# A change to a kernel

A Trainium2 kernel in raw Bass. Each change is traced through the code before it is run; then its result is given, and at the end why.

## The inputs

From the reference program:

~~~python
kernel_name = 'mk_perceiver_d1_seqx_r2_924c67'
~~~

The reference program's inputs, by name, type and shape:

~~~text
x: float32 [16, 128, 512]
ctx_1024: float32 [16, 2048, 512]
L0_xattn_wq: float32 [512, 512]
L0_xattn_bq: float32 [512]
L0_xattn_wk: float32 [512, 512]
L0_xattn_bk: float32 [512]
L0_xattn_wv: float32 [512, 512]
L0_xattn_bv: float32 [512]
L0_xattn_wo: float32 [512, 512]
L0_xattn_bo: float32 [512]
L0_attn_ln1_scale: float32 [512]
L0_attn_ln1_bias: float32 [512]
L0_attn_wq: float32 [512, 16, 32]
L0_attn_wk: float32 [512, 16, 32]
L0_attn_wv: float32 [512, 16, 32]
L0_attn_wo: float32 [16, 32, 512]
L0_attn_ln2_scale: float32 [512]
L0_attn_ln2_bias: float32 [512]
L0_attn_w1: float32 [512, 2048]
L0_attn_b1: float32 [2048]
L0_attn_w2: float32 [2048, 512]
L0_attn_b2: float32 [512]
L0_ffn_w_gate: float32 [1408, 512]
L0_ffn_w_up: float32 [1408, 512]
L0_ffn_w_down: float32 [512, 1408]
~~~

## The kernel

This version passes the check below. Parts that the changes do not touch are left out, as marked.

~~~python
import numpy as np
import concourse.bass as bass
from concourse import mybir
from contextlib import ExitStack
F32 = mybir.dt.float32
F32R = mybir.dt.float32r
ACT = mybir.ActivationFunctionType
ALU = mybir.AluOpType
AX = mybir.AxisListType
P = 128
B, S, D = 16, 128, 512
KEYS = 2048
NH, DH = 16, 32
DC = D // P
HG = P // DH
KC = 512
NKC = KEYS // KC
KT = KEYS // P
TPC = KC // P
MT = 4
START = 1
LOW = 15.25
CUTS = ((0, 0), (0, 1), (1, 0))
class Scope:
    def __init__(self, nc, stack, tag):
        self.nc, self.stack, self.tag, self.sems = nc, stack, tag, []
        stack.callback(lambda: nc.clear_and_free_semaphores(self.sems))
    def sb(self, name, shape, dtype=F32):
        return self.stack.enter_context(self.nc.sbuf_tensor(f"{self.tag}_{name}", shape, dtype))
    def at(self, name, shape, dtype, kb):
        return self.nc.alloc_sbuf_tensor_at(name, shape, dtype, offset=int((LOW + kb) * 1024))
    def ps(self, name, shape):
        return self.stack.enter_context(self.nc.psum_tensor(f"{self.tag}_{name}", shape, F32))
    def sem(self, name):
        self.sems.append(self.nc.alloc_semaphore(f"{self.tag}_{name}"))
        return self.sems[-1]
    def block(self):
# ... lines 38 to 45 stand in the diff
def split_matmul(pe, out, lhs, rhs, first=True, last=True):
    for n, (a, b) in enumerate(CUTS):
        mm = pe.matmul(out, lhs[a], rhs[b], start=first and n == 0, stop=last and n == 2)
    return mm
NORM_LINKS = 6
def norm_stats(dve, src, st, eps, chain, before, var_ready):
    dve.bn_stats(st[:, 0:6], src).then_inc(chain, 1)
    dve.wait_ge(chain, before + 1)
    halves = st[:, 0:6].rearrange("p (e k) -> p k e", e=2)
    dve.tensor_reduce(st[:, 6:8], halves[:, 1:3], AX.X, ALU.add).then_inc(chain, 1)
    dve.tensor_tensor(st[:, 10:11], st[:, 1:2], st[:, 4:5], ALU.subtract).then_inc(chain, 1)
    dve.wait_ge(chain, before + 3)
    dve.tensor_scalar(st[:, 8:9], st[:, 6:7], 0.5, None, ALU.mult).then_inc(chain, 1)
    dve.tensor_scalar(st[:, 7:8], st[:, 7:8], 1.0 / D, eps, ALU.mult, ALU.add).then_inc(chain, 1)
    dve.tensor_scalar(st[:, 10:11], st[:, 10:11], st[:, 10:11], 0.25, ALU.mult, ALU.mult).then_inc(chain, 1)
    dve.wait_ge(chain, before + 6)
    dve.tensor_tensor(st[:, 9:10], st[:, 7:8], st[:, 10:11], ALU.add).then_inc(var_ready, 1)
class Stage:
    pass
def q_stage(nc, sc, bank, x, wq, bq, q_all, id_t, raw):
    scale = float(DH) ** -0.5
    NM = B // MT
# ... lines 68 to 74 left out
    st = sc.at("q_st", [P, MT, 12], F32, 203.25)
    rstd = sc.at("q_rstd", [P, MT], F32, 203.5)
    half = sc.at("q_half", [P, MT], F32, 203.625)
# ... lines 78 to 80 left out
    w_loaded, b_loaded = sc.sem("q_w_loaded"), sc.sem("q_b_loaded")
    w_hi, w_ready, bias_ready = sc.sem("q_w_hi"), sc.sem("q_w_ready"), sc.sem("q_bias")
    chain, var_ready, rstd_ready, y_ready = sc.sem("q_chain"), sc.sem("q_var"), sc.sem("q_rstd"), sc.sem("q_y_ready")
    turned, yT_hi, yT_ready = sc.sem("q_turned"), sc.sem("q_yT_hi"), sc.sem("q_yT_ready")
    projected, q_ready, half_set = sc.sem("q_projected"), sc.sem("q_ready"), sc.sem("q_half_set")
    stored = [sc.sem(f"q_stored{k}") for k in range(2)]
    x_v = x.rearrange("(m j) p d -> m p j d", j=MT)
    q_v = q_all.rearrange("(m j) g p s -> m g p j s", j=MT)
    def load_x(sp, m):
        await_count(sp, y_ready, m * MT)
        for j in range(MT):
            sp.dma_start(x_t[:, j], x_v[m][:, j]).then_inc(x_loaded[j], 16)
    def load_weights(sp):
        sp.dma_start(raw[:], wq).then_inc(w_loaded, 16)
        sp.dma_start(b_t[:], bq).then_inc(b_loaded, 16)
    def store(sp, m):
        for g in range(DC):
            sp.wait_ge(q_ready, START + m * DC + (g + 1))
            sp.dma_start(q_v[m][g], q_out[:, g % 2]).then_inc(stored[g % 2], 16)
    def await_stored(eng, m):
        for k in range(2):
            eng.wait_ge(stored[k], START + 32 * (m + 1))
    def set_half(pool):
# ... lines 104 to 111 stand in the diff
            act.activation(w[0][:, c], raw[:, c], ACT.Copy).then_inc(w_hi, 1)
        act.wait_ge(b_loaded, START + 16)
        act.mul(bs_t[:], b_t[:], scale).then_inc(bias_ready, 1)
        act.wait_ge(bias_ready, START + 1)
    def turned_hi(act, m):
        for j in range(MT):
            act.wait_ge(turned, START + m * MT + (j + 1))
            act.activation(yT[0][:, :, j * S:(j + 1) * S], tr[:, j].rearrange("p (c s) -> p c s", c=DC),
                           ACT.Copy).then_inc(yT_hi, 1)
    def scaled_out(act, m):
        for g in range(DC):
            act.wait_ge(projected, START + m * DC + (g + 1))
            if m or g >= 2:
                act.wait_ge(stored[g % 2], START + m * 32 + 16 * (g // 2))
# ... lines 126 to 138 stand in the diff
        for c in range(DC):
            dve.wait_ge(w_hi, START + c + 1)
            dve.tensor_tensor(w[1][:, c], raw[:, c], w[0][:, c].bitcast(F32), ALU.subtract).then_inc(w_ready, 1)
    def turned_lo(dve, m):
        for j in range(MT):
            dve.wait_ge(yT_hi, START + m * MT + (j + 1))
            hi = yT[0][:, :, j * S:(j + 1) * S]
            dve.tensor_tensor(yT[1][:, :, j * S:(j + 1) * S], tr[:, j].rearrange("p (c s) -> p c s", c=DC),
                              hi.bitcast(F32), ALU.subtract).then_inc(yT_ready, 1)
    def turn(pe, m):
        for j in range(MT):
            pe.wait_ge(y_ready, START + m * MT + (j + 1))
            for c in range(DC):
                t = pe.transpose(tr[:, j, c * P:(c + 1) * P], y_t[:, j, c * P:(c + 1) * P], id_t[:])
            t.then_inc(turned, 1)
    def project(pe, m):
        pe.wait_ge(yT_ready, START + m * MT + MT)
        pe.wait_ge(w_ready, START + DC)
        for g in range(DC):
            await_count(pe, q_ready, m * DC + g - 1)
            for c in range(DC):
                mm = split_matmul(pe, pr[:, g % 2], [k[:, c, g * P:(g + 1) * P] for k in w],
                                  [k[:, c] for k in yT], c == 0, c == DC - 1)
            mm.then_inc(projected, 1)
    def await_out(pe):
# ... lines 164 to 169 stand in the diff
    q.turn, q.project, q.await_out, q.yT_ready = turn, project, await_out, yT_ready
    return q
def await_count(eng, sem, value):
    if not isinstance(value, int) or value > 0:
        eng.wait_ge(sem, START + value)
PRODUCT_ORDER = (2, 3, 0, 1)
UNROLL = 4
class Tile:
    def __init__(self, n, k):
        self.n, self.k = n, k
    def back(self, d):
        return Tile(self.n + (self.k - d) // UNROLL, (self.k - d) % UNROLL)
    def count(self, per=1, plus=0):
        return self.n * (UNROLL * per) + (self.k * per + plus)
    def ring(self, n):
        return self.k % n
    def exists(self):
        return not isinstance(self.n, int) or 0 <= self.n < B // UNROLL
def pipeline(nc, eng, step, depth, first=0):
    for k in range(first, UNROLL):
        step(Tile(0, k))
    with looped(nc, eng, 1, B // UNROLL) as n:
# ... lines 192 to 195 left out
def self_stage(nc, sc, banks, att, x, wo, bo, ln1, w_qkv, wo2, ln2, resid, y2, id_t, ones):
    eps_k = 0.001
    weights = (wo, *w_qkv, wo2)
    w_t = [[sc.at(f"s_w{n}_{k}", [P, DC, D], F32R, kb + 8 * k) for k in range(2)]
# ... lines 200 to 204 left out
    half = sc.at("s_half", [P, 1], F32, 205.5)
    st = sc.at("s_st", [P, 3, 12], F32, 205.625)
    rstd = sc.at("s_rstd", [P, 3], F32, 205.875)
# ... lines 208 to 229 left out
    w_hi, w_ready, rows_loaded = sc.sem("s_w_hi"), sc.sem("s_w_ready"), sc.sem("s_rows")
# ... lines 231 to 237 left out
    rstd_ready = [sc.sem(f"s_rstd{k}") for k in range(3)]
# ... lines 239 to 249 left out
    def load_weights(sp, n):
        await_count(sp, w_ready, n - 1)
# ... lines 252 to 259 left out
        await_count(sp, attT_lo, s.count(plus=-1))
        sp.dma_start(att_t[:, s.ring(2)], att_v[s.n][s.k]).then_inc(att_loaded[s.ring(2)], 16)
        await_count(sp, xbo_ready, s.count(plus=-1))
        sp.dma_start(x_t[:, s.ring(2)], x_v[s.n][s.k]).then_inc(x_loaded[s.ring(2)], 16)
    def sync(sp):
# ... lines 265 to 273 left out
        pipeline(nc, sp, step, 4, first=2)
# ... lines 275 to 277 left out
    def constants(pool):
        pool.memset(half[:], -0.5).then_inc(set_up, 1)
# ... lines 280 to 283 left out
    def rsqrt(pool, k, s):
        pool.wait_ge(var[k], START + s.count(plus=1))
        pool.tensor_tensor(rstd[:, k:k + 1], st[:, k, 9:10], half[:], ALU.pow).then_inc(rstd_ready[k], 1)
# ... lines 287 to 308 left out
    def gpsimd(pool):
        pipeline(nc, pool, lambda s: pool_step(pool, s), 3, first=1)
# ... lines 311 to 336 left out
    def scalar(act):
# ... lines 338 to 343 left out
        pipeline(nc, act, step, 3, first=2)
    def stats(dve, k, src, s):
        norm_stats(dve, src, st[:, k], 1e-5 if k == 0 else 1e-6, linked[k], START + s.count(NORM_LINKS), var[k])
    def normalise(dve, k, dst, src, s, done):
        dve.wait_ge(rstd_ready[k], START + s.count(plus=1))
        dve.tensor_scalar(dst, src, st[:, k, 8:9], rstd[:, k:k + 1], ALU.subtract, ALU.mult).then_inc(done, 1)
    def weights_lo(dve, n):
        dve.wait_ge(w_hi, START + n + 1)
        dve.tensor_tensor(w_t[n][1][:], w_raw[:, n % 2], w_t[n][0][:].bitcast(F32), ALU.subtract).then_inc(w_ready, 1)
# ... lines 353 to 419 left out
    def vector(dve):
# ... lines 421 to 426 left out
        pipeline(nc, dve, step, 3, first=2)
    def transposes(pe, dst, src, done):
        for c in range(DC):
            mm = pe.transpose(dst[:, c * P:(c + 1) * P], src[:, c * P:(c + 1) * P], id_t[:])
        mm.then_inc(done, 1)
    def query_keys(pe, e, first):
        for g in range(DC):
            cols = slice(g * P, (g + 1) * P)
            for j in PRODUCT_ORDER[first:first + 2]:
# ... lines 436 to 439 left out
    def product(pe, dst, lhs, n, e, done):
        w = w_t[n]
        if isinstance(e.n, int) and e.n == 0 and e.k == 0:
            pe.wait_ge(w_ready, START + n + 1)
# ... lines 444 to 469 left out
    def tensor(pe):
# ... lines 471 to 521 left out
        pipeline(nc, pe, step, 3, first=2)
# ... lines 523 to 531 left out
def attention_phase(nc, x, wq, bq, ctx, wk, bk, wv, bv, ident, wo, bo, ln1, w_qkv, wo2, ln2,
                    q_all, attT, resid, y2):
    NS = NKC * DC
    ADDS = NS - DC
    LAST = B - 1
    def items(s):
        if s < DC:
            return [("k", 0, s)]
        c, half = divmod(s - DC, DC)
        if half < 2:
            return [("v", c, 2 * half), ("v", c, 2 * half + 1)]
        return [("k", c + 1, 2 * half - 4), ("k", c + 1, 2 * half - 3)]
    with ExitStack() as stack:
        sc = Scope(nc, stack, "a")
# ... lines 546 to 548 left out
        probsT = sc.at("x_probsT", [P, 2, HG, TPC, S], F32, 65)
# ... lines 550 to 557 left out
        id_t = sc.at("x_id", [P, P], F32, 105)
        shift_in = sc.at("x_shift_in", [P, P], F32, 105.5)
        shift = sc.at("x_shift", [P, S], F32R, 106)
        maxima = sc.at("x_maxima", [P, NKC, NH], F32, 106.5)
# ... lines 562 to 573 left out
        loaded, w_hi, w_ready, set_up = sc.sem("x_loaded"), sc.sem("x_w_hi"), sc.sem("x_w_ready"), sc.sem("x_set_up")
        wk_loaded, wv_loaded, id_loaded = sc.sem("x_wk_loaded"), sc.sem("x_wv_loaded"), sc.sem("x_id_loaded")
# ... lines 576 to 582 left out
        turned, shift_ready = sc.sem("x_turned"), sc.sem("x_shift_ready")
        scored, exped, pv_done = sc.sem("x_scored"), sc.sem("x_exped"), sc.sem("x_pv_done")
        paired, summed, added, den_done = sc.sem("x_paired"), sc.sem("x_summed"), sc.sem("x_added"), sc.sem("x_den_done")
        recip_ready, normed, out_ready, stored = (
            sc.sem("x_recip_ready"), sc.sem("x_normed"), sc.sem("x_out_ready"), sc.sem("x_stored"))
        q = q_stage(nc, sc, bank, x, wq, bq, q_all, id_t, raw[2])
        late = self_stage(nc, sc, bank, attT, x, wo, bo, ln1, w_qkv, wo2, ln2, resid, y2, id_t, ones)
        FIRST, SECOND = Tile(0, 0), Tile(0, 1)
        def rows(j):
            return slice(j * DH, (j + 1) * DH)
        def cols(n, m):
            return slice(n * m, (n + 1) * m)
        def add_up(eng, i, s):
            eng.wait_ge(exped, START + i * NS + (s + 1))
            eng.wait_ge(summed, START + i * NS + s)
            eng.tensor_tensor(pairs[:], probsT[:, s % 2, :, 0:2], probsT[:, s % 2, :, 2:4], ALU.add).then_inc(paired, 1)
            eng.wait_ge(paired, START + i * NS + (s + 1))
            if s < DC:
                eng.wait_ge(den_done, START + i)
                eng.tensor_tensor(total[:, s], pairs[:, :, 0], pairs[:, :, 1], ALU.add).then_inc(summed, 1)
            else:
                eng.wait_ge(added, START + i * ADDS + (s - DC))
                eng.tensor_tensor(part[:], pairs[:, :, 0], pairs[:, :, 1], ALU.add).then_inc(summed, 1)
                eng.wait_ge(summed, START + i * NS + (s + 1))
                eng.tensor_tensor(total[:, s % DC], total[:, s % DC], part[:], ALU.add).then_inc(added, 1)
        block = sc.block()
        @block.sync
        def _(sp):
            def load_ctx(n, c):
                await_count(sp, ctx_ready, n * NKC + c)
                sp.dma_start(ctx_raw[:], ctx[n][c]).then_inc(ctx_loaded, 16)
            def load_q_max(n):
                await_count(sp, m_done, n * NS)
                sp.dma_start(q_max[:], q_all[n].rearrange("g p s -> p g s")).then_inc(q_max_loaded, 16)
            def load_q(i):
                await_count(sp, scored, i * NS)
                sp.dma_start(q_t[:], q_all[i].rearrange("g p s -> p g s")).then_inc(q_loaded, 16)
            def store(i):
                sp.wait_ge(out_ready, START + (i + 1))
                sp.dma_start(attT[i], out_t[:]).then_inc(stored, 16)
            def macro(i, ahead=True):
                load_ctx(i + 1, 1)
                load_q_max(i + 1)
                load_ctx(i + 1, 2)
                load_ctx(i + 1, 3)
                if ahead:
                    load_ctx(i + 2, 0)
# ... lines 630 to 637 stand in the diff
                q.store(sp, m)
                if m == 0:
                    q.await_stored(sp, 0)
                    load_q_max(0)
                    load_q(0)
                if m + 2 < B // MT:
                    q.load_x(sp, m + 2)
                if m + 1 < NKC:
                    load_ctx(0, m + 1)
            load_ctx(1, 0)
            q.await_stored(sp, B // MT - 1)
            with looped(nc, sp, 0, B - 2) as i:
                macro(i)
            macro(B - 2, ahead=False)
            sp.wait_ge(v_done, START + B * KT)
            sp.wait_ge(stored, START + 16 * LAST)
            late.load_weights(sp, 0)
            late.load_tile(sp, FIRST)
            late.load_first_rows(sp)
            late.load_weights(sp, 1)
            late.load_tile(sp, SECOND)
            late.load_weights(sp, 2)
# ... lines 660 to 665 left out
        @block.gpsimd
        def _(pool):
            def split_ctx(n, c):
                pool.wait_ge(ctx_loaded, START + (n * NKC + c + 1) * 16)
                await_count(pool, v_done, n * KT + (c - 1) * TPC)
                pool.tensor_tensor(ctx_t[0][:, c % 2], ctx_raw[:], one[:].to_broadcast([P, DC, KC]),
                                   ALU.mult).then_inc(ctx_hi, 1)
                pool.wait_ge(ctx_hi, START + n * NKC + (c + 1))
                pool.tensor_tensor(ctx_t[1][:, c % 2], ctx_raw[:], ctx_t[0][:, c % 2].bitcast(F32),
                                   ALU.subtract).then_inc(ctx_ready, 1)
            def add_bias(i):
                pool.wait_ge(normed, START + (i + 1))
                pool.wait_ge(stored, START + i * 16)
                pool.tensor_tensor(out_t[:].rearrange("p (g s) -> p g s", g=DC),
                                   recip[:].rearrange("p (g s) -> p g s", g=DC),
                                   bv_t[:].rearrange("p (g o) -> p g o", o=1).to_broadcast([P, DC, S]),
                                   ALU.add).then_inc(out_ready, 1)
            def macro(i, ahead=True):
                for s in range(NS):
                    add_up(pool, i, s)
                    if s in (1, 5, 9):
                        split_ctx(i + 1, (s + 3) // 4)
                    if ahead and s == 13:
                        split_ctx(i + 2, 0)
                add_bias(i)
            q.set_half(pool)
            pool.memset(one[:], 1.0).then_inc(set_up, 1)
            pool.memset(ones[:], 1.0).then_inc(set_up, 1)
            pool.memset(shift_in[:], 0.0).then_inc(set_up, 1)
            late.constants(pool)
# ... lines 696 to 701 stand in the diff
            q.await_stored(pool, B // MT - 1)
            with looped(nc, pool, 0, B - 2) as i:
                macro(i)
            macro(B - 2, ahead=False)
            pool.wait_ge(late.rows_loaded, START + 48)
            pool.wait_ge(scored, START + B * NS)
            late.pool_step(pool, FIRST)
            add_bias(LAST)
            pool.wait_ge(late.rows_loaded, START + 80)
            late.gpsimd(pool)
        @block.scalar
        def _(act):
            def item(n, kind, c, t):
                if kind == "k":
                    act.wait_ge(k_done, START + n * NS + (c * DC + t + 1))
                    act.activation(k_t[:, t, cols(c, KC)], proj[:, t % 2], ACT.Identity,
                                   bias=bk_t[:, t:t + 1]).then_inc(k_ready, 1)
                else:
                    act.wait_ge(v_done, START + n * KT + (c * TPC + t + 1))
                    act.activation(v_t[:, c * TPC + t, :], proj[:, t % 2], ACT.Copy).then_inc(v_ready, 1)
            def exp(i, s):
                act.wait_ge(scored, START + i * NS + (s + 1))
                act.wait_ge(pv_done, START + i * NS + max(s - 1, 0))
                act.wait_ge(paired, START + i * NS + max(s - 1, 0))
                act.activation(probsT[:, s % 2].rearrange("p j t s -> p (j t s)"),
                               scores.rearrange("p j n -> p (j n)"), ACT.Exp).then_inc(exped, 1)
            def copy_shift(n):
                act.wait_ge(turned, START + (n + 1))
                act.activation(shift[:], scores[:, 0, 0:S], ACT.Copy).then_inc(shift_ready, 1)
            def macro(i):
                copy_shift(i)
                item(i, "v", NKC - 1, TPC - 1)
                for s in range(NS):
                    exp(i, s)
                    for it in items(s):
# ... lines 737 to 742 stand in the diff
            act.dma_start(bv_t[:], bv).then_inc(loaded, 16)
            q.weights_hi(act)
            q.turned_hi(act, 0)
            for n, (sem, w) in enumerate(((wk_loaded, wk_t), (wv_loaded, wv_t))):
                act.wait_ge(sem, START + 16)
                act.activation(w[0][:], raw[n][:], ACT.Copy).then_inc(w_hi, 1)
            act.wait_ge(loaded, START + 32)
            q.scaled_out(act, 0)
            for c in range(NKC):
                for g in range(DC):
                    item(0, "k", c, g)
                if c:
                    q.scaled_out(act, c)
                for v in range(TPC if c < NKC - 1 else TPC - 1):
                    item(0, "v", c, v)
                if c < NKC - 1:
                    q.turned_hi(act, c + 1)
            with looped(nc, act, 0, LAST) as i:
                macro(i)
            copy_shift(LAST)
            item(LAST, "v", NKC - 1, TPC - 1)
# ... lines 764 to 772 left out
        @block.vector
        def _(dve):
# ... lines 775 to 804 left out
            for n, w in enumerate((wk_t, wv_t)):
                dve.wait_ge(w_hi, START + n + 1)
                dve.tensor_tensor(w[1][:], raw[n][:], w[0][:].bitcast(F32), ALU.subtract).then_inc(w_ready, 1)
            dve.wait_ge(id_loaded, START + 16)
            for g in range(DC):
                dve.tensor_reduce(pick_col[:, g:g + 1], id_t[:].rearrange("p (j r) -> p j r", r=DH)[:, :, 2 * g:2 * g + 2],
# ... lines 811 to 814 left out
            for c in range(NKC):
                if c < NKC - 1:
# ... lines 817 to 819 left out
                if c < NKC - 1:
# ... lines 821 to 834 left out
        @block.tensor
        def _(pe):
            def item(n, kind, c, t):
                if kind == "k":
                    if t == 0:
                        pe.wait_ge(ctx_ready, START + n * NKC + (c + 1))
                    if t >= 2:
                        pe.wait_ge(k_ready, START + n * NS + (c * DC + t - 1))
                    else:
                        await_count(pe, v_ready, n * KT + ((c - 1) * TPC + t + 3))
                    for d in range(DC):
                        mm = split_matmul(pe, proj[:, t % 2], [w[:, d, cols(t, P)] for w in wk_t],
                                          [x[:, c % 2, d] for x in ctx_t], d == 0, d == DC - 1)
                    mm.then_inc(k_done, 1)
                else:
                    if t >= 2:
                        pe.wait_ge(v_ready, START + n * KT + (c * TPC + t - 1))
                    else:
                        pe.wait_ge(k_ready, START + n * NS + (c * DC + t + 3))
                    for d in range(DC):
                        if (c, t, d) == (NKC - 1, TPC - 1, DC - 1):
                            turn(n)
                        mm = split_matmul(pe, proj[:, t % 2], [x[:, c % 2, d, cols(t, P)] for x in ctx_t],
                                          [w[:, d] for w in wv_t], d == 0, d == DC - 1)
                    mm.then_inc(v_done, 1)
# ... lines 860 to 867 left out
            def score(i, s):
# ... lines 869 to 872 left out
                for j in range(HG):
                    pe.matmul(scores[:, j], pick[rows(j), g],
                              shift[rows(j)].rearrange("p (o s) -> p o s", o=1).to_broadcast([DH, TPC, S]),
                              start=True, stop=False)
                for t in range(TPC):
                    for j in range(HG):
                        mm = pe.matmul(scores[:, j, cols(t, S)], k_t[rows(j), g, cols(c * TPC + t, P)],
                                       q_t[rows(j), g], start=False, stop=t == TPC - 1)
                mm.then_inc(scored, 1)
            def weigh(i, s):
# ... lines 883 to 886 left out
                if g == 0:
                    pe.wait_ge(v_ready, START + i * KT + (c + 1) * TPC)
                for t in range(TPC):
                    for j in range(HG):
                        mm = pe.matmul(acc[rows(j), g], v_t[:, c * TPC + t, cols(g * HG + j, DH)], probsT[:, s % 2, j, t],
                                       start=s == 0 and t == 0, stop=s == NS - 1 and t == TPC - 1)
# ... lines 893 to 899 left out
            def turn(n):
                pe.wait_ge(shift_cols, START + 2 * n + 2)
                pe.transpose(scores[:, 0, 0:P], shift_in[:], id_t[:]).then_inc(turned, 1)
            def macro(i):
                item(i, "v", NKC - 1, TPC - 1)
                for s in range(NS):
# ... lines 906 to 913 left out
                    for it in todo[:1]:
                        item(i + 1, *it)
                    if s >= DC:
                        pe.wait_ge(exped, START + i * NS + (s + 1))
                        top(i + 1, s - DC)
                    for it in todo[1:]:
                        item(i + 1, *it)
                weigh(i, NS - 1)
                for v in range(TPC):
                    m = NS - DC + v
                    pe.wait_ge(maxed, START + (i + 1) * NS + m)
                    top(i + 1, m)
                    if v < TPC - 1:
                        item(i + 1, "v", NKC - 1, v)
                denominators(i)
            pe.wait_ge(id_loaded, START + 16)
            q.turn(pe, 0)
            q.project(pe, 0)
            pe.wait_ge(w_ready, START + 2)
            pe.wait_ge(picked, START + 2 * DC)
            pe.wait_ge(set_up, START + 3)
            for c in range(NKC):
                for g in range(DC):
                    item(0, "k", c, g)
# ... lines 938 to 949 stand in the diff
            q.await_out(pe)
            with looped(nc, pe, 0, LAST) as i:
                macro(i)
            item(LAST, "v", NKC - 1, TPC - 1)
            for s in range(NS):
                if s:
                    pe.wait_ge(exped, START + LAST * NS + s)
                score(LAST, s)
                if s:
                    weigh(LAST, s - 1)
                if s == 10:
                    pe.wait_ge(v_ready, START + B * KT)
                    late.input_product(pe, FIRST)
            weigh(LAST, NS - 1)
            denominators(LAST)
            late.tensor(pe)
HID = 2048
FT = HID // P
FF = 1408
BLOCK = 16
WCOLS = 3 * FF * D // P
# ... lines 971 to 1008 left out
def mlp_phase(nc, y2, w1, b1, w2, b2, ident, w_ff, resid, x2, wq_ff):
    with ExitStack() as stack:
        sc = Scope(nc, stack, "m")
# ... lines 1012 to 1017 left out
        id_t = sc.sb("id", [P, P])
# ... lines 1019 to 1027 left out
        w_loaded = [sc.sem(f"w_loaded{k}") for k in range(2)]
        w_hi, w_ready, loaded = sc.sem("w_hi"), sc.sem("w_ready"), sc.sem("loaded")
# ... lines 1030 to 1042 left out
        block = sc.block()
        @block.sync
        def _(sp):
            def load_weights(f):
                await_count(sp, w_ready, 2 * (f - 1))
                sp.dma_start(w_raw[:, f % 2, 0].rearrange("p (c n) -> p c n", c=DC), w1[f]).then_inc(w_loaded[f % 2], 16)
                sp.dma_start(w_raw[:, f % 2, 1], w2[:, f]).then_inc(w_loaded[f % 2], 16)
# ... lines 1050 to 1052 left out
            def macro(m, first=False, last=False):
                if not first:
# ... lines 1055 to 1057 left out
                for f in range(FT):
                    if first and f + 2 < FT:
# ... lines 1060 to 1071 left out
            sp.dma_start(id_t[:], ident).then_inc(loaded, 16)
# ... lines 1073 to 1080 left out
            macro(0, first=True)
# ... lines 1082 to 1089 left out
        @block.gpsimd
        def _(pool):
            for f in range(FT):
                for n, (raw, w) in enumerate(weight_halves(f)):
                    pool.wait_ge(w_hi, START + 2 * f + n + 1)
                    pool.tensor_tensor(w[1], raw, w[0].bitcast(F32), ALU.subtract).then_inc(w_ready, 1)
            pool.wait_ge(loaded, START + 48)
            with looped(nc, pool, 0, NM) as m:
                pool.wait_ge(r_loaded, START + m * 16 + 16)
                for j in range(MT):
                    pool.tensor_tensor(r_t[:, j], r_t[:, j], b2_t[:], ALU.add).then_inc(rb_ready, 1)
        @block.scalar
        def _(act):
            def split_weights(f):
                act.wait_ge(w_loaded[f % 2], START + 32 * (f // 2 + 1))
                for raw, w in weight_halves(f):
                    act.activation(w[0], raw, ACT.Copy).then_inc(w_hi, 1)
            def input_hi(m, j):
                act.wait_ge(turned, START + m * MT + (j + 1))
                act.activation(yT[0][:, :, j * S:(j + 1) * S], tr[:, j % 2].rearrange("p (c s) -> p c s", c=DC),
                               ACT.Copy).then_inc(yT_hi, 1)
            def macro(m, first=False, last=False):
                for f in range(FT):
                    if first and 1 <= f < FT - 1:
                        split_weights(f + 1)
                    act.wait_ge(hid_done, START + m * FT + (f + 1))
                    act.wait_ge(h_lo, START + m * FT + max(f - 1, 0))
                    act.activation(hf[:, f % 2], hid[:, f % 2], ACT.Gelu_apprx_tanh,
                                   bias=b1_t[:, f:f + 1]).then_inc(gelu_done, 1)
                    act.wait_ge(gelu_done, START + m * FT + (f + 1))
                    act.activation(hT[0][:, f % 2], hf[:, f % 2], ACT.Copy).then_inc(h_hi, 1)
                if not last:
                    for j in range(MT):
                        input_hi(m + 1, j)
            split_weights(0)
            act.wait_ge(loaded, START + 48)
            for j in range(MT):
                input_hi(0, j)
            split_weights(1)
            macro(0, first=True)
            with looped(nc, act, 1, NM - 1) as m:
                macro(m)
            macro(NM - 1, last=True)
        @block.vector
        def _(dve):
            def input_lo(m, j):
                dve.wait_ge(yT_hi, START + m * MT + (j + 1))
                dve.tensor_tensor(yT[1][:, :, j * S:(j + 1) * S], tr[:, j % 2].rearrange("p (c s) -> p c s", c=DC),
                                  yT[0][:, :, j * S:(j + 1) * S].bitcast(F32), ALU.subtract).then_inc(yT_lo, 1)
            def macro(m, last=False):
                for f in range(FT):
                    dve.wait_ge(h_hi, START + m * FT + (f + 1))
                    dve.tensor_tensor(hT[1][:, f % 2], hf[:, f % 2], hT[0][:, f % 2].bitcast(F32),
                                      ALU.subtract).then_inc(h_lo, 1)
                    if f < QPER:
                        q = m * QPER + f
                        dve.wait_ge(ff_loaded[f % 2], START + m * 16 * ((QPER + 1 - f % 2) // 2) + 16 * (f // 2 + 1))
                        dve.wait_ge(ff_stored[f % 2], START + m * 16 * ((QPER + 1 - f % 2) // 2) + 16 * (f // 2))
                        quantise(dve, ff_dst[:, f % 2], ff_src[:, f % 2], ff_mag[:], sc4, QW, q_chain,
                                 START + q * QLINKS, rounded, START + q).then_inc(ff_ready, 1)
                if not last:
                    for j in range(MT):
                        input_lo(m + 1, j)
                dve.wait_ge(rb_ready, START + m * MT + MT)
                dve.wait_ge(stored, START + m * 16)
                for j in range(MT):
                    dve.wait_ge(acc_done, START + m * MT + (j + 1))
                    dve.tensor_tensor(out_t[:, j], acc[:, j], r_t[:, j], ALU.add).then_inc(out_ready, 1)
            for j in range(MT):
                input_lo(0, j)
            macro(0)
            with looped(nc, dve, 1, NM - 1) as m:
                macro(m)
            macro(NM - 1, last=True)
        @block.tensor
        def _(pe):
            pe.wait_ge(loaded, START + 48)
            def turn(m, j):
                pe.wait_ge(y_loaded, START + m * 16 + 16)
                pe.wait_ge(yT_lo, START + m * MT + max(j - 1, 0))
                for c in range(DC):
                    mm = pe.transpose(tr[:, j % 2, c * P:(c + 1) * P], y_t[:, j, c * P:(c + 1) * P], id_t[:])
                mm.then_inc(turned, 1)
            def macro(m, first=False, last=False):
                def hidden(f):
                    if first:
                        pe.wait_ge(w_ready, START + 2 * f + 2)
                    pe.wait_ge(gelu_done, START + m * FT + max(f - 1, 0))
                    for c in range(DC):
                        mm = split_matmul(pe, hid[:, f % 2], [w[:, c, f * P:(f + 1) * P] for w in w1_t],
                                          [a[:, c] for a in yT], c == 0, c == DC - 1)
                    mm.then_inc(hid_done, 1)
                def output(f):
                    pe.wait_ge(h_lo, START + m * FT + (f + 1))
                    if f == 0:
                        pe.wait_ge(out_ready, START + m * MT)
                    for j in range(MT):
                        mm = split_matmul(pe, acc[:, j], [a[:, f % 2, j * S:(j + 1) * S] for a in hT],
                                          [w[:, f] for w in w2_t], f == 0, f == FT - 1)
                        if f == FT - 1:
                            mm.then_inc(acc_done, 1)
                pe.wait_ge(yT_lo, START + m * MT + MT)
                hidden(0)
                for f in range(1, FT):
                    hidden(f)
                    if f == FT - 1 and not last:
                        turn(m + 1, 0)
                        turn(m + 1, 1)
                    output(f - 1)
                if not last:
                    turn(m + 1, 2)
                    turn(m + 1, 3)
                output(FT - 1)
            for j in range(MT):
                turn(0, j)
            macro(0, first=True)
            with looped(nc, pe, 1, NM - 1) as m:
                macro(m)
            macro(NM - 1, last=True)
FC = FF // P
CHUNKS = ((0, 512), (512, 512), (1024, 384))
def ffn_phase(nc, x2, wq_ff, ident, out):
    with ExitStack() as stack:
        sc = Scope(nc, stack, "f")
# ... lines 1214 to 1216 left out
        id_t, half = sc.sb("id", [P, P]), sc.sb("half", [P, 1])
# ... lines 1218 to 1228 left out
        st, rstd = sc.sb("st", [P, 12]), sc.sb("rstd", [P, 1])
# ... lines 1230 to 1233 left out
        for t in range(FC + DC):
            if t < FC:
                for k, w in enumerate((gT, uT)):
                    first = (k * FF + t * P) * D
                    loads.append((t, slice(k * D, (k + 1) * D), w_flat[first:first + P * D], D))
                    pieces.append((t, k * D, DC, *(a[:, :, t * P:(t + 1) * P] for a in w)))
            else:
                r = t - FC
                first = 2 * FF * D + r * P * FF
                loads.append((t, slice(0, FF), w_flat[first:first + P * FF], FF))
# ... lines 1244 to 1250 left out
        w_loaded = [sc.sem(f"w_loaded{k}") for k in range(4)]
        w_turned, w_hi, w_lo = sc.sem("w_turned"), sc.sem("w_hi"), sc.sem("w_lo")
        x_loaded = [sc.sem(f"x_loaded{k}") for k in range(UNROLL)]
        linked, var, rstd_ready, xn_ready = sc.sem("linked"), sc.sem("var"), sc.sem("rstd"), sc.sem("xn_ready")
# ... lines 1255 to 1262 left out
        block = sc.block()
# ... lines 1264 to 1266 left out
        @block.sync
        def _(sp):
            sp.dma_start(id_t[:], ident).then_inc(set_up, 16)
            for t, cols, src, width in loads:
                await_count(sp, w_turned, pieces_before(t - 3))
                sp.dma_start(w_in[t % 4][:, cols], src.rearrange("(p n) -> p n", n=width)).then_inc(w_loaded[t % 4], 16)
            def step(s):
                if s.exists():
                    await_count(sp, out_ready, s.count(plus=-3))
                    sp.dma_start(x_t[:, s.k], x_v[s.n][s.k]).then_inc(x_loaded[s.k], 16)
                e = s.back(3)
                if e.exists():
                    sp.wait_ge(out_ready, START + e.count(plus=1))
                    sp.dma_start(out_v[e.n][e.k], out_t[:, e.ring(2)]).then_inc(stored[e.ring(2)], 16)
            pipeline(nc, sp, step, 3)
            for k in range(2):
                sp.wait_ge(stored[k], START + 8 * B)
        @block.gpsimd
        def _(pool):
            pool.memset(half[:], -0.5).then_inc(set_up, 1)
            pool.wait_ge(set_up, START + 17)
            pool.wait_ge(w_turned, START + len(pieces))
            def scaled(dst, src, scale, done):
                nb = scale.shape[-1]
                pool.tensor_tensor(in_blocks(dst), in_blocks(src), spread(scale, nb), ALU.mult).then_inc(done, 1)
            def scale_back(e, g):
                cols = slice(CHUNKS[g][0], sum(CHUNKS[g]))
                pool.wait_ge(h_rounded, START + e.count(3, g + 1))
                scaled(hq[:, e.ring(2), cols], hq[:, e.ring(2), cols], h_scales(g)[1], hq_ready)
            def step(s):
                e1 = s.back(1)
                if s.exists():
                    pool.wait_ge(var, START + s.count(plus=1))
                    pool.tensor_tensor(rstd[:], st[:, 9:10], half[:], ALU.pow).then_inc(rstd_ready, 1)
                    pool.wait_ge(x_chain, START + s.count(7, 4))
                    await_count(pool, tx, s.count(plus=-1))
                    scaled(xq[:, s.ring(2)], xn[:], x_sc4[3][:], zx)
                for g in range(3):
                    cols = slice(CHUNKS[g][0], sum(CHUNKS[g]))
                    if e1.exists():
                        pool.wait_ge(h_chain, START + e1.count(12, 4 * g + 4))
                        await_count(pool, th, e1.count(3, g - 5))
                        scaled(hq[:, e1.ring(2), cols], h[:, cols], h_scales(g)[3], zh)
                    if g == 0 and s.exists():
                        pool.wait_ge(x_rounded, START + s.count(plus=1))
                        scaled(xq[:, s.ring(2)], xq[:, s.ring(2)], x_sc4[1][:], xq_ready)
                    if g > 0 and e1.exists():
                        scale_back(e1, g - 1)
                if e1.exists():
                    scale_back(e1, 2)
            pipeline(nc, pool, step, 2)
        @block.scalar
        def _(act):
            for n, (t, col, count, hi, lo) in enumerate(pieces):
                act.wait_ge(w_turned, START + n + 1)
                act.activation(hi, bank[n % 8][:, 0:count * P].rearrange("p (c n) -> p c n", c=count),
                               ACT.Copy).then_inc(w_hi, 1)
            def step(s):
                e1, e2 = s.back(1), s.back(2)
                for g in range(3):
                    if e1.exists():
                        c, m = CHUNKS[g]
                        b = (3 * e1.k + g) % 2
                        act.wait_ge(gate, START + e1.count(3, g + 1))
                        await_count(act, h_ready, e1.count(3, g - 1))
                        act.activation(sg[:, b, 0:m], bank[b][:, 0:m], ACT.Silu).then_inc(silu, 1)
                    if e2.exists():
                        c, m = CHUNKS[g]
                        b = (3 * e2.k + g) % 2
                        act.wait_ge(th, START + e2.count(3, g + 1))
                        act.activation(hT[0][:, c:c + m], bank[4 + b][:, 0:m], ACT.Copy).then_inc(hT_hi, 1)
                if s.exists():
                    act.wait_ge(tx, START + s.count(plus=1))
                    act.activation(xT[0][:], bank[6][:], ACT.Copy).then_inc(xT_hi, 1)
            pipeline(nc, act, step, 2)
        @block.vector
        def _(dve):
# ... lines 1344 to 1352 left out
            def step(s):
                e1, e2, e3 = (s.back(d) for d in (1, 2, 3))
                if s.exists():
                    dve.wait_ge(x_loaded[s.k], START + s.n * 16 + 16)
                    norm_stats(dve, x_t[:, s.k], st, 1e-5, linked, START + s.count(NORM_LINKS), var)
                    dve.wait_ge(rstd_ready, START + s.count(plus=1))
                    dve.tensor_scalar(xn[:], x_t[:, s.k], st[:, 8:9], rstd[:], ALU.subtract,
# ... lines 1360 to 1397 left out
        @block.tensor
        def _(pe):
            pe.wait_ge(set_up, START + 17)
            for n, (t, col, count, hi, lo) in enumerate(pieces):
                pe.wait_ge(w_loaded[t % 4], START + loads_until(t))
                await_count(pe, w_lo, n - 7)
                for c in range(count):
                    mm = pe.transpose(bank[n % 8][:, c * P:(c + 1) * P], w_in[t % 4][:, col + c * P:col + (c + 1) * P],
                                      id_t[:])
                mm.then_inc(w_turned, 1)
            pe.wait_ge(w_lo, START + len(pieces))
            def step(s):
                e1, e2 = s.back(1), s.back(2)
                for g in range(3):
# ... lines 1412 to 1423 left out
                    if e2.exists():
# ... lines 1425 to 1427 left out
                        for n in range(m // P):
                            mm = pe.transpose(bank[4 + b][:, n * P:(n + 1) * P],
                                              hq[:, e2.ring(2), col + n * P:col + (n + 1) * P], id_t[:])
                        mm.then_inc(th, 1)
                if s.exists():
                    pe.wait_ge(xq_ready, START + s.count(plus=1))
                    await_count(pe, xT_lo, s.count())
                    for c in range(DC):
                        mm = pe.transpose(bank[6][:, c * P:(c + 1) * P], xq[:, s.ring(2), c * P:(c + 1) * P], id_t[:])
# ... lines 1437 to 1446 left out
def build_program(nc, a, out):
# ... lines 1448 to 1451 left out
    attention_phase(nc, a["x"], a["xwq"], a["xbq"], a["ctx"], a["xwk"], a["xbk"], a["xwv"], a["xbv"], a["ident"],
                    a["xwo"], a["xbo"], (a["ln1_scale"], a["ln1_bias"]), (a["wq"], a["wk"], a["wv"]), a["wo"],
                    (a["ln2_scale"], a["ln2_bias"]), q_all, attT, resid, y2)
    mlp_phase(nc, y2, a["w1"], a["b1"], a["w2"], a["b2"], a["ident"], a["w_ff"], resid,
              x2, wq_ff)
    ffn_phase(nc, x2, wq_ff, a["ident"], out)
def kernel(x, ctx_1024, L0_xattn_wq, L0_xattn_bq, L0_xattn_wk, L0_xattn_bk, L0_xattn_wv, L0_xattn_bv, L0_xattn_wo,
# ... lines 1459 to 1471 left out
    ctx = np.asarray(ctx_1024).reshape(B, NKC, KC, DC, P).transpose(0, 1, 4, 3, 2)
    w_ff = np.concatenate([np.asarray(w).ravel() for w in (L0_ffn_w_gate, L0_ffn_w_up, L0_ffn_w_down)])        .reshape(P, WCOLS)
    w1 = np.asarray(L0_attn_w1).reshape(DC, P, FT, P).transpose(2, 1, 0, 3)
    arrays = {
        "x": np.asarray(x), "ctx": ctx, "ident": np.eye(P, dtype=np.float32),
# ... lines 1477 to 1496 left out
~~~

## The check

Each version is built for the chip and then run in the instruction-level simulator with its race detector on. The run must end, and the outputs must be finite and agree with the reference within bounds. A version can fail by a data race, a semaphore race, a deadlock, NaN or inf, wrong values, a read of memory that it has not written, or a refusal by the build. The simulator fills memory that was never written with NaN and refuses most reads of bytes that still belong to an earlier tile.

## Change 1, to the kernel above

~~~diff
--- before.py
+++ after.py
@@ -38,8 +38,24 @@
         with self.nc.Block() as first:
             @first.gpsimd
             def _(pool):
-                for sem in self.sems:
+                for sem in self.sems[0::5]:
                     pool.sem_inc(sem, START)
+            @first.sync
+            def _(sp):
+                for sem in self.sems[1::5]:
+                    sp.sem_inc(sem, START)
+            @first.scalar
+            def _(act):
+                for sem in self.sems[2::5]:
+                    act.sem_inc(sem, START)
+            @first.vector
+            def _(dve):
+                for sem in self.sems[3::5]:
+                    dve.sem_inc(sem, START)
+            @first.tensor
+            def _(pe):
+                for sem in self.sems[4::5]:
+                    pe.sem_inc(sem, START)
         return self.stack.enter_context(self.nc.Block())
 def looped(nc, eng, start, end):
     return nc.Fori(start, end, engines=[eng.engine], hint_back_edge=True)
@@ -104,8 +120,13 @@
         pool.memset(half[:], -0.5).then_inc(half_set, 1)
     def inverse_root(pool, m):
         pool.wait_ge(half_set, START + 1)
-        pool.wait_ge(var_ready, START + m * MT + MT)
-        pool.tensor_tensor(rstd[:], st[:, :, 9], half[:], ALU.pow).then_inc(rstd_ready, 1)
+        if m == 0:
+            for j in range(MT):
+                pool.wait_ge(var_ready, START + j + 1)
+                pool.tensor_tensor(rstd[:, j:j + 1], st[:, j, 9:10], half[:, j:j + 1], ALU.pow).then_inc(rstd_ready, 1)
+        else:
+            pool.wait_ge(var_ready, START + m * MT + MT)
+            pool.tensor_tensor(rstd[:], st[:, :, 9], half[:], ALU.pow).then_inc(rstd_ready, 1)
     def weights_hi(act):
         act.wait_ge(w_loaded, START + 16)
         for c in range(DC):
@@ -126,13 +147,14 @@
             act.activation(q_out[:, g % 2].rearrange("p j s -> p (j s)"), pr[:, g % 2], ACT.Identity,
                            bias=bs_t[:, g:g + 1], scale=scale).then_inc(q_ready, 1)
     def normalise(dve, m):
-        await_count(dve, rstd_ready, m)
+        if m:
+            dve.wait_ge(rstd_ready, START + MT + m - 1)
         for j in range(MT):
             dve.wait_ge(x_loaded[j], START + m * 16 + 16)
             norm_stats(dve, x_t[:, j], st[:, j], 1e-5, chain, START + m * MT * NORM_LINKS + j * NORM_LINKS, var_ready)
-        dve.wait_ge(rstd_ready, START + m + 1)
         await_count(dve, turned, m * MT)
         for j in range(MT):
+            dve.wait_ge(rstd_ready, START + (MT + m if m else j + 1))
             dve.tensor_scalar(y_t[:, j], x_t[:, j], st[:, j, 8:9], rstd[:, j:j + 1],
                               ALU.subtract, ALU.mult).then_inc(y_ready, 1)
     def weights_lo(dve):
@@ -164,6 +186,7 @@
         pe.wait_ge(q_ready, START + NM * DC)
     q = Stage()
     q.load_x, q.load_weights, q.store, q.await_stored = load_x, load_weights, store, await_stored
+    q.w_loaded, q.w_ready = w_loaded, w_ready
     q.set_half, q.inverse_root = set_half, inverse_root
     q.weights_hi, q.turned_hi, q.scaled_out = weights_hi, turned_hi, scaled_out
     q.normalise, q.weights_lo, q.turned_lo = normalise, weights_lo, turned_lo
@@ -630,8 +653,8 @@
                 load_q(i + 1)
                 store(i)
             q.load_x(sp, 0)
+            sp.dma_start(id_t[:], ident).then_inc(id_loaded, 16)
             q.load_weights(sp)
-            sp.dma_start(id_t[:], ident).then_inc(id_loaded, 16)
             load_ctx(0, 0)
             q.load_x(sp, 1)
             for m in range(B // MT):
@@ -696,6 +719,8 @@
             pool.wait_ge(set_up, START + 3)
             for c in range(NKC):
                 q.inverse_root(pool, c)
+                if c == 0:
+                    pool.wait_ge(q.w_ready, START + DC)
                 split_ctx(0, c)
             split_ctx(1, 0)
             pool.wait_ge(loaded, START + 32)
@@ -737,6 +762,7 @@
                         item(i + 1, *it)
                 for v in range(TPC - 1):
                     item(i + 1, "v", NKC - 1, v)
+            act.wait_ge(q.w_loaded, START + 16)
             act.dma_start(raw[0][:], wk).then_inc(wk_loaded, 16)
             act.dma_start(raw[1][:], wv).then_inc(wv_loaded, 16)
             act.dma_start(bk_t[:], bk).then_inc(loaded, 16)
@@ -938,12 +964,12 @@
                 if c:
                     q.project(pe, c)
                 for v in range(TPC):
-                    if c < NKC - 1 or v < TPC - 1:
-                        item(0, "v", c, v)
                     if v == 0:
                         pe.wait_ge(q.yT_ready, START + (c + 1) * MT)
                     await_count(pe, maxed, c * DC + v)
                     top(0, c * DC + v)
+                    if c < NKC - 1 or v < TPC - 1:
+                        item(0, "v", c, v)
                 if c < NKC - 1:
                     pe.wait_ge(maxed, START + (c + 1) * DC)
                     q.turn(pe, c + 1)
~~~

### Trace

1. The hunks in order.
 - `Scope.block`: the START increments of all semaphores, formerly on gpsimd, are dealt out to five engines by `self.sems[k::5]`.
 - `inverse_root`: m == 0 becomes four [P,1] pow operations, each incrementing `rstd_ready`; m ≥ 1 keeps one [P,4] operation.
 - `normalise`: new `rstd_ready` counts, with the wait inside the j loop.
 - `q.w_loaded` and `q.w_ready` are exported.
 - sync: the `id_t` load moves ahead of the q weights.
 - gpsimd: waits for `q.w_ready` at c == 0, before `split_ctx(0, 0)`.
 - scalar: waits for `q.w_loaded` before its four loads.
 - tensor prologue: `top(0, c*DC+v)` now precedes `item(0,"v",c,v)`.

2. START increments. Do the slices cover every semaphore exactly once? Index i goes to slice i mod 5, offsets 0 to 4, so each gets one START. All increments sit in the block `first`, which closes before `return self.stack.enter_context(self.nc.Block())`. No wait in `first` touches them. The phase waits come after that block, as they did before.

3. Is the previous phase's clear ordered with the increments? The callback `self.nc.clear_and_free_semaphores(self.sems)` runs after the main block has closed, and the next phase's `first` follows. If the clear is issued from gpsimd with no barrier behind it, the old gpsimd increments followed it on one queue. The new scalar, vector, tensor and sync increments would not, and a lost START would leave waits short. The printed lines do not say which engine clears, or whether a barrier follows, and the Trainium skill does not say. The attention phase comes first and has no such predecessor; the mlp and ffn phases do. This stays an open risk.

4. `rstd_ready` counts, m = 0. gpsimd waits `var_ready` ≥ 1+1, reads `st[:, 0, 9:10]`, writes `rstd[:, 0:1]`, and the semaphore reaches 2. For j = 3 it reaches 5. Vector waits START + j + 1 = 2, 3, 4, 5, so column j is present before `tensor_scalar` reads it. For m = 1, gpsimd takes the count to 6 and vector waits START + MT + 1 = 6. For m = 3 both sides are at 8. The counts match.

5. Statistics reuse. At m = 1 vector waits START + MT + 0 = 5, meaning all four m = 0 pow operations have finished reading `st` before `bn_stats` rewrites it. At m = 3 it waits 7, which is the m = 2 operation. At m = 0 gpsimd reads `st[:, j, 9]` while vector may write `st[:, j+1]`; those are disjoint bytes.

6. Does the earlier normalise of j = 0 see its mean `st[:, 0, 8:9]`? `norm_stats` waits `chain` to `before + 6` after that write, and all four stats groups are issued before the second loop. So the same-engine read after write has a semaphore behind it. Rewriting `rstd` at m = 1 needs `var_ready` ≥ 9, whose increments come from vector instructions queued behind the m = 0 reads. Vector is strict FIFO, and the m = 1 statistics also pass several `chain` waits.

7. Operands. `rstd[:, j:j+1]`, `st[:, j, 9:10]` and `half[:, j:j+1]` are all [P,1] fp32 in SBUF, which gpsimd may use. `half` is [P, MT] and is memset under `half_set`, which `inverse_root` waits for.

8. The moved `id_t` load shares no semaphore with w or b: `id_loaded` still receives 16 and its waiters want START + 16. `load_x(sp, 0)` and `load_weights` wait for nothing, so `w_loaded` always reaches 17. The new scalar wait cannot stick, and sync needs nothing from scalar before issuing that load.

9. Can gpsimd's wait on `q.w_ready` ≥ 5 close a cycle? `w_ready` needs `w_hi` from scalar's `q.weights_hi`, which needs only `w_loaded`. Vector issues `weights_lo` at a point left out. On tensor, `project(0)` waits for `w_ready` START + DC before any K item, so nothing produced by a K item can be required ahead of `weights_lo`. The four pow operations precede the wait, so vector's normalise(0) is fed. gpsimd's withheld product is only `ctx_ready`, first needed on tensor after `project(0)`. Sync first waits for `ctx_ready` in `load_ctx(0, 1)`, after `q.store(sp, 0)`, which does not depend on `ctx_ready`. The visible lines show no cycle.

10. The reordered `top`. Its body is left out; `score` and the maxima shape suggest that index c*DC+v reads K group v of chunk c. Which `k_ready` has tensor seen? Item k with t = 3 waited c*DC + 2, so top of v = 0 has group 0. Item v0 waits c*DC + 3 before top of v = 1, and item v1 waits c*DC + 4 before top of v = 2 and v = 3. At c = 3 the final top 15 follows item v2, with `k_ready` ≥ 16 already seen. The steady loop's tail issues `top(i+1, m)` before `item(i+1,"v",NKC-1,v)` too, with the same coverage by its printed waits.

11. PSUM under `top`. `turn` into `tr` waits for `maxed`, which points to shared banks. The wait `q.yT_ready, START + (c+1)*MT` stays ahead of top v = 0 and was already met in `project(c)`. `await_count(pe, maxed, c*DC+v)` stays ahead of every top. Item v writes `proj[:, t % 2]` with its own waits inside `item`, all unchanged.

12. Can the later item starve a wait that top needs? Top v = 1 needs `maxed` c*DC+1. If vector runs normalise(c+1) first, gpsimd must pass `split_ctx(0, c)`, which needs `v_done` of chunk c-1 only, and that chunk's items are issued. At c = 0 q_max arrives from sync after `q.store(sp, 0)` and `await_stored`, fed by `scaled_out(0)`, which scalar issues before its first K item. None of this needs item v of chunk c. After the loop `turn(c+1)` still waits for `maxed` (c+1)*DC.

13. Weighing. The q counts and the new scalar wait close on printed lines. The riskiest new access is the START increment from engines other than gpsimd beside the previous phase's clear; the closing of `first` orders it with all later waits, but its order against the clear is unprinted. Next is top v = 0 ahead of item v0, closed by the `k_ready` wait in item k with t = 3. A pass is forecast, with a semaphore race as the main alternative.

Verdict before the run: it passes the check (chance of passing: 66 in 100).

### Result

The version failed with a semaphore race.

~~~text
SemaphoreRace: SP (I-6923) increments semaphore 101:m_w_loaded1 from 0 to 1 but is not ordered after Pool (I-6912), which cleared it: on hardware the increment may land before that and be discarded.
~~~

## Trying a fix

Step 3 found it: SP's START increment of `m_w_loaded1` (0 to 1) has no order after Pool's clear. The repair can put a closed block between the clear and every non-Pool increment, in `Scope.block`, so that the mlp and ffn phases are both covered.

~~~diff
--- before.py
+++ after.py
@@ -41,4 +41,5 @@
                 for sem in self.sems[0::5]:
                     pool.sem_inc(sem, START)
+        with self.nc.Block() as first:
             @first.sync
             def _(sp):
~~~

Pool's slice now follows the clear in Pool's queue and has a block of its own, as the whole list had in the passing kernel. The closing of that block orders the other four engines' increments, and the closing of the second orders all waits. Every semaphore still gets one START. The remaining risk is that closing a block orders less than assumed, or that this message hid a fault in the left-out body of `top`. The first risk is small, because the passing kernel relied on the same closing. Chance of passing: 88 in 100.

The patched version passed the check.

The run confirms that a closed block holding Pool's slice orders the other four engines' increments behind the clear; no chip ran the patched version. The patch cures the fault and keeps the deal over five engines. It gives up the overlap of Pool's increments with the others. In the attention phase, which no earlier phase's clear precedes, the extra block is more order than needed. The other hunks passed with it and were not tested alone.

## Why change 1 failed

The deciding rule comes from the message: an increment not ordered after the clear may land first and be discarded. In the passing kernel gpsimd issued every START increment in program order behind its own clear, and the closing of `first` ordered the other engines' waits behind those.

A chip could be harmed too (not run). The Trainium skill's architecture overview says engines run in parallel and synchronise only through semaphores. With START lost, `act.wait_ge(w_loaded[f % 2], START + 32 * (f // 2 + 1))` would want 33 at f = 1, where two loads give 32. Sync's later odd loads wait on `w_ready`, so a hang is likely.

The trace in hindsight. Step 3 found the exact place and the right mechanism, then left it as "an open risk". Step 13 named the order against the clear as unprinted and a semaphore race as the main alternative, yet forecast a pass. The closing of `first` concerns what follows the increment, whereas the danger lies in what precedes it. The printed code shows the callback running outside any block, and no wait stands at the head of the new engine bodies. Step 2 checked only coverage and later waits.

Step 12 also misreads a count. `await_count(pool, v_done, n * KT + (c - 1) * TPC)` asks for chunks up to c-2, not chunk c-1. Its conclusion gets stronger, since less is required. Step 9 is wrong that "gpsimd's withheld product is only `ctx_ready`": `q.inverse_root(pool, 1)` is queued behind the same wait, so the `rstd_ready` increment for m = 1 is withheld too. That would close a cycle if vector's `weights_lo`, whose place is left out, came after its normalise(1); the patched version ran to its end, so no such cycle exists. Step 10 rests on a guess at the body of `top`, which is not printed. The patched version keeps that order and the new `rstd_ready` counts, so neither was a fault under the check.

To carry over. When semaphore increments move to other engines, check what orders each one after the last clear of that semaphore. An order that came from sharing the clearing engine's queue is lost by the move.
